# A change to a kernel

A Trainium2 kernel in Tile for eight cores. Each change is traced through the code before it is run; then its result is given, and at the end why.

## The inputs

From the reference program:

~~~python
kernel_name = 'mk_adaln_attn_ffn_d1_seqx_r8_fb44ea'
~~~

The reference program's inputs, by name, type and shape, before any split over the cores:

~~~text
x: bfloat16 [64, 32, 512]
cond_128: bfloat16 [64, 128]
fside_S_0: bfloat16 [32]
L0_cond_W0: bfloat16 [128, 128]
L0_cond_b0: bfloat16 [128]
L0_cond_W1: bfloat16 [128, 128]
L0_cond_b1: bfloat16 [128]
L0_cond_W2: bfloat16 [128, 8]
L0_cond_b2: bfloat16 [8]
L0_cond_weight: bfloat16 [8, 32, 32, 1]
L0_cond_bias_k: bfloat16 [8, 32]
L0_attn_Wq: bfloat16 [512, 512]
L0_attn_Wkv: bfloat16 [512, 32]
L0_attn_Wo: bfloat16 [512, 512]
L0_cond2_weight: bfloat16 [32, 8, 9]
L0_cond2_c_weight: bfloat16 [32, 128]
L0_ffn_W_org: bfloat16 [512, 512]
L0_ffn_lora_down: bfloat16 [8, 512, 64]
L0_ffn_lora_up: bfloat16 [8, 64, 512]
L0_ffn_lora_keys: bfloat16 [8, 128]
L0_ffn_Wq: bfloat16 [128, 512]
~~~

## The kernel

This version passes the check below.

~~~python
import ml_dtypes
import numpy as np
import concourse.bass as bass
from concourse import mybir
from concourse.libnrt import PhysicalAddress, logical_to_physical_core_id
from concourse.replica_groups import get_dma_mask_from_physical
BF = mybir.dt.bfloat16
FP = mybir.dt.float32
HF = mybir.dt.float16
ACTF = mybir.ActivationFunctionType
ALU = mybir.AluOpType
AX = mybir.AxisListType
ET = mybir.EngineType
def input_shard_spec():
    return {
        "x": (("core_a", "core_b", "hbm"), None, None),
        "cond_128": (("core_a", "core_b", "hbm"), None),
    }
def _const_tables():
    p = np.arange(128)
    a = np.zeros((128, 270), np.float32)
    a[:, 0:128] = np.eye(128)
    a[:, 128:132] = (p[:, None] // 32) == np.arange(4)[None, :]
    a[:, 132:136] = 0.25 * (((p[:, None] // 16) % 4) == np.arange(4)[None, :])
    a[:, 136:140] = ((p[:, None] % 32) // 8) == np.arange(4)[None, :]
    a[:, 140:142] = ((p[:, None] // 32) % 2) == np.arange(2)[None, :]
    a[:, 142:270] = (p[:, None] % 32) == (p[None, :] % 32)
    sel = np.zeros((8, 256), np.float32)
    for t in range(2):
        sel[:, 128 * t:128 + 128 * t] = np.arange(8)[:, None] == (4 * t + p[None, :] // 32)
    slopes = np.array([(2.0 ** (-0.25)) ** (i + 1) for i in range(32)], np.float32)
    q = np.arange(32)
    rel = (q[None, :] - q[:, None]).astype(np.float32)
    bias = slopes[None, :, None] * rel[:, None, :]
    bias = np.where((q[None, :] <= q[:, None])[:, None, :], bias, -1e30)
    hi = bias.astype(ml_dtypes.bfloat16)
    lo = np.where(bias > -1e29, bias - hi.astype(np.float32), 0.0)
    b = np.zeros((128, 512), np.float32)
    for j in range(2):
        hs = [8 * n + 4 * j + i for n in (0, 2, 1, 3) for i in range(4)]
        b[64 * j:64 * j + 32] = hi.astype(np.float32)[:, hs].reshape(32, 512)
        b[64 * j + 32:64 * j + 64] = lo[:, hs].reshape(32, 512)
    def split3(z):
        r = []
        for _ in range(3):
            w = z.astype(ml_dtypes.bfloat16).astype(np.float32)
            r.append(w)
            z = z - w
        return np.stack(r)
    c = np.zeros((70, 1152), np.float32)
    for gq in range(8):
        h = 8 * (0, 2, 1, 3)[gq % 4] + 4 * (gq // 4) + p // 32
        k = p % 32
        sl = slice(128 * gq, 128 * gq + 128)
        c[0:16, sl] = np.arange(16)[:, None] == (4 * (gq % 4) + p // 32)[None, :]
        c[32:64, sl] = q[:, None] == k[None, :]
        c[64:67, sl] = split3((slopes[h] * k).astype(np.float32))
        c[67:70, sl] = split3(-slopes[h])
    c[32:64, 1024:] = np.where(q[:, None] > (p % 32)[None, :], -1e30, 0.0)
    c[64:67, 1024:] = 1.0
    c[67:70, 1024:] = (p % 32)[None, :]
    return tuple(z.astype(ml_dtypes.bfloat16) for z in (a, b, sel, c))
def kernel(tc, ins, outs):
    nc = tc.nc
    v, s, g, t_, y_ = nc.vector, nc.scalar, nc.gpsimd, nc.tensor, nc.sync
    out = outs[0]
    ta, tb, ts, tl = _const_tables()
    ca_d = nc.inline_tensor(ta, name="const_a")
    cs_d = nc.inline_tensor(ts, name="const_s")
    cb_d = nc.inline_tensor(tb, name="const_b")
    cl_d = nc.inline_tensor(tl, name="const_l")
    with (
        tc.tile_pool(name="sb", bufs=1) as sb,
        tc.tile_pool(name="psum", bufs=1, space=bass.MemoryType.PSUM) as pp,
    ):
        def sbt(name, shape, dt=BF):
            return sb.tile(shape, dt, name=name, tag=name)
        def ps(t, shape=(128, 512), dt=FP):
            return pp.tile(list(shape), dt, name=f"w{t}", tag=f"w{t}", bufs=2)
        def ps2(t):
            return pp.tile([128, 1024], FP, name=f"S{t}", tag=f"S{t}", bufs=1)
        def bc(ap, dim, n):
            a = ap.unsqueeze(dim)
            sh = list(a.shape)
            sh[dim] = n
            return a.broadcast_to(sh)
        recv = [sbt("recv0", [128, 8, 512])] + [sbt(f"recv1{k}", [128, 8, 256]) for k in range(2)]
        osb = [sbt("osb0", [128, 512])] + [sbt(f"osb1{k}", [128, 256]) for k in range(2)]
        condT, cond = sbt("condT", [128, 8]), sbt("cond", [8, 128])
        W0, W1b, W2b = sbt("W0", [128, 128]), sbt("W1b", [128, 128]), sbt("W2b", [128, 8])
        W1, W2 = sbt("W1", [128, 128], FP), sbt("W2", [128, 8], FP)
        b0, b1, b2 = sbt("b0", [1, 128]), sbt("b1", [1, 128]), sbt("b2", [1, 8])
        ca, cb, csel = sbt("ca", [128, 270]), sbt("cb", [128, 512]), sbt("csel", [8, 256])
        cl = sbt("cl", [70, 1152])
        p32 = sbt("p32", [32, 465])
        x = [sbt(f"x{t}", [128, 512]) for t in range(2)]
        Wq, Wkv, Wo = sbt("Wq", [128, 4, 512]), sbt("Wkv", [128, 4, 32]), sbt("Wo", [128, 4, 512])
        Worg, down, up = sbt("Worg", [128, 4, 512]), sbt("down", [128, 8, 4, 64]), sbt("up", [128, 4, 512])
        Wqf, keys = sbt("Wqf", [128, 512]), sbt("keys", [8, 128])
        ones = sbt("ones", [128, 128])
        xp = [sbt(f"xp{t}", [128, 520]) for t in range(2)]
        ysr = [sbt(f"ysr{t}", [128, 4, 4, 32]) for t in range(2)]
        xr = ins["x"].rearrange("(t b) s h -> t (b s) h", t=2)
        dum = sbt("dum", [128, 1], FP)
        v.memset(dum[:], 0.0)
        v.memset(ones[:], 1.0)
        s.activation(dum[:], dum[:], ACTF.Gelu)
        y_.dma_start(out=condT[:], in_=ins["cond_128"].rearrange("b d -> d b"))
        y_.dma_start(out=W0[:], in_=ins["L0_cond_W0"][:, :])
        y_.dma_start(out=b0[:], in_=ins["L0_cond_b0"][:].unsqueeze(0))
        y_.dma_start(out=W1b[:], in_=ins["L0_cond_W1"][:, :])
        y_.dma_start(out=b1[:], in_=ins["L0_cond_b1"][:].unsqueeze(0))
        g.dma_start(out=W2b[:], in_=ins["L0_cond_W2"][:, :])
        g.dma_start(out=b2[:], in_=ins["L0_cond_b2"][:].unsqueeze(0))
        g.dma_start(out=p32[:, 256:264], in_=ins["L0_cond_bias_k"].rearrange("k o -> o k"))
        y_.dma_start(out=p32[:, 0:256].rearrange("o (k i) -> o k i", k=8),
                     in_=ins["L0_cond_weight"].rearrange("k o i one -> o k (i one)"))
        y_.dma_start(out=ca[:], in_=ca_d[:, :])
        y_.dma_start(out=x[0][:], in_=xr[0])
        y_.dma_start(out=Wkv[:], in_=ins["L0_attn_Wkv"].rearrange("(c p) n -> p c n", p=128))
        y_.dma_start(out=x[1][:], in_=xr[1])
        y_.dma_start(out=cb[:], in_=cb_d[:, :])
        y_.dma_start(out=Wq[:], in_=ins["L0_attn_Wq"].rearrange("(c p) n -> p c n", p=128))
        g.dma_start(out=p32[:, 264:336], in_=ins["L0_cond2_weight"].rearrange("o i t -> o (i t)"))
        g.dma_start(out=p32[:, 336:464], in_=ins["L0_cond2_c_weight"][:, :])
        g.dma_start(out=p32[:, 464:465], in_=ins["fside_S_0"][:].unsqueeze(1))
        g.dma_start(out=cl[:], in_=cl_d[:, :])
        y_.dma_start(out=Worg[:], in_=ins["L0_ffn_W_org"].rearrange("(c p) n -> p c n", p=128))
        g.dma_start(out=cond[:], in_=ins["cond_128"][:, :])
        g.dma_start(out=csel[:], in_=cs_d[:, :])
        g.dma_start(out=keys[:], in_=ins["L0_ffn_lora_keys"][:, :])
        wor = ins["L0_attn_Wo"].rearrange("(n m e) o -> n e m o", n=2, m=4)
        for n in range(2):
            y_.dma_start(out=Wo[64 * n:64 * n + 64], in_=wor[n])
        y_.dma_start(out=Wqf[:], in_=ins["L0_ffn_Wq"][:, :])
        y_.dma_start(out=down[:].rearrange("p e c r -> p e (c r)"),
                     in_=ins["L0_ffn_lora_down"].rearrange("e (p c) r -> p e (c r)", c=4))
        y_.dma_start(out=up[:], in_=ins["L0_ffn_lora_up"].rearrange("(ch e) r o -> (e r) ch o", e=2))
        ident = ca[:, 0:128]
        m4, m8, mg, m2 = ca[:, 128:132], ca[:, 132:136], ca[:, 136:140], ca[:, 140:142]
        ind = ca[:, 142:270]
        with tc.collective(replica_groups=[list(range(8))], shared_outs=[r[:] for r in recv], sems=3) as cc:
            p1 = ps(0)
            t_.matmul(p1[:, 0:8], lhsT=W0[:], rhs=condT[:], start=True, stop=False)
            t_.matmul(p1[:, 0:8], lhsT=b0[:], rhs=ones[0:1, 0:8], start=False, stop=True)
            h1 = sbt("h1", [128, 8], FP)
            s.activation(h1[:], p1[:, 0:8], ACTF.Gelu)
            v.tensor_copy(W1[:], W1b[:])
            v.tensor_copy(W2[:], W2b[:])
            p2 = ps(1)
            t_.matmul(p2[:, 0:8], lhsT=W1[:], rhs=h1[:], start=True, stop=False)
            t_.matmul(p2[:, 0:8], lhsT=b1[:], rhs=ones[0:1, 0:8], start=False, stop=True)
            h2r = sbt("h2r", [128, 8, 32], FP)
            s.activation(h2r[:], bc(p2[:, 0:8], 2, 32), ACTF.Gelu)
            s.activation(dum[:], dum[:], ACTF.Exp)
            p3 = ps(0)
            for t in range(2):
                t_.matmul(p3[:, 8 * t:8 * t + 8],
                          lhsT=h2r[:, 4 * t:4 * t + 4, :].rearrange("p b o -> p (b o)"), rhs=W2[:],
                          start=True, stop=False)
                t_.matmul(p3[:, 8 * t:8 * t + 8], lhsT=ones[0:1, :], rhs=b2[:], start=False, stop=True)
            prep = ps(1)
            t_.matmul(prep[:, 0:264], lhsT=ind[0:32], rhs=p32[:, 0:264], start=True, stop=True)
            lm = sbt("lm", [128, 2], FP)
            v.tensor_reduce(lm[:], p3[:, 0:16].rearrange("p (t k) -> p t k", t=2), AX.X, ALU.max, negate=True)
            att = sbt("att", [128, 2, 8], FP)
            ls = sbt("ls", [128, 2], FP)
            for t in range(2):
                s.activation(att[:, t, :], p3[:, 8 * t:8 * t + 8], ACTF.Exp, bias=lm[:, t:t + 1],
                             accum_out=ls[:, t:t + 1])
            prm = sbt("prm", [128, 264])
            v.tensor_copy(prm[:], prep[:, 0:264])
            lr = sbt("lr", [128, 2], FP)
            aggT, dagb, tmps = [], [], []
            for t, e in ((0, v), (1, g)):
                tmp = sbt(f"aggtmp{t}", [128, 8, 33], FP)
                e.tensor_tensor(tmp[:, :, 0:32], prm[:, 0:256].rearrange("p (k i) -> p k i", k=8),
                                bc(att[:, t, :], 2, 32), ALU.mult)
                e.tensor_tensor(tmp[:, :, 32], prm[:, 256:264], att[:, t, :], ALU.mult)
                tmps.append(tmp)
            for t in range(2):
                agg = sbt(f"agg{t}", [128, 33], FP)
                v.tensor_reduce(agg[:], tmps[t][:].rearrange("p k i -> p i k"), AX.X, ALU.add)
                if t == 0:
                    v.reciprocal(lr[:], ls[:])
                v.tensor_scalar(agg[:], agg[:], lr[:, t:t + 1], None, ALU.mult)
                agt = sbt(f"agt{t}", [128, 32], FP)
                v.transpose(agt[:], agg[:, 0:32])
                ab = sbt(f"aggT{t}", [128, 4, 32], HF)
                v.tensor_tensor(ab[:], bc(agt[:], 1, 4), bc(m4, 2, 32), ALU.mult)
                aggT.append(ab)
                db = sbt(f"dagb{t}", [128, 128], HF)
                s.activation(db[:], ident, ACTF.Copy, scale=agg[:, 32:33])
                dagb.append(db)
            WkR = sbt("WkR", [128, 4, 128])
            for c in range(4):
                g.tensor_copy(WkR[:, c, :].rearrange("p (h d) -> p h d", h=8), bc(Wkv[:, c, 0:16], 1, 8))
            Rm = [[sbt(f"Rm{t}{j}", [70, 128]) for j in range(2)] for t in range(2)]
            Vb = [sbt(f"Vb{t}", [128, 4, 68]) for t in range(2)]
            for t in range(2):
                g.tensor_copy(Vb[t][:, :, 64:68], bc(m4, 1, 4))
                for j in range(2):
                    g.tensor_copy(Rm[t][j][:], cl[:, 1024:1152])
            for t in range(2):
                g.memset(xp[t][:, 0:4], 0.0)
                g.memset(xp[t][:, 516:520], 0.0)
                g.memset(ysr[t][:], 0.0)
            S = [None, None]
            st = [dict(), dict()]
            def stage_sb(t):
                sp = ps2(t)
                for hf in range(2):
                    t_.matmul(sp[:, hf * 512:(hf + 1) * 512], lhsT=ind[64 * hf:64 * hf + 64],
                              rhs=cb[64 * hf:64 * hf + 64], start=True, stop=True, skip_group_check=True)
                S[t] = sp
            def stage_a(t):
                pcT = ps(t)
                for c in range(4):
                    cs_ = slice(c * 128, (c + 1) * 128)
                    t_.matmul(pcT[:, cs_], lhsT=x[t][:, cs_], rhs=aggT[t][:].rearrange("p b o -> p (b o)"),
                              start=True, stop=False)
                    t_.matmul(pcT[:, cs_], lhsT=ones[:], rhs=dagb[t][:], start=False, stop=True)
                cT = sbt(f"cT{t}", [128, 4, 128], HF)
                s.copy(cT[:, 0:2].rearrange("p c n -> p (c n)"), pcT[:, 0:256])
                v.tensor_copy(cT[:, 2:4].rearrange("p c n -> p (c n)"), pcT[:, 256:512])
                st[t]["cT"] = cT
            def stage_kv(t):
                cT = st[t]["cT"]
                pkv = ps(t)
                for c in range(4):
                    t_.matmul(pkv[:, 0:128], lhsT=WkR[:, c, :], rhs=cT[:, c, :],
                              start=(c == 0), stop=(c == 3))
                for c in range(4):
                    t_.matmul(pkv[:, 128:144], lhsT=cT[:, c, :], rhs=Wkv[:, c, 16:32], start=(c == 0), stop=(c == 3))
                Kb = sbt(f"Kb{t}", [128, 4, 4, 32], HF)
                v.tensor_tensor(Kb[:], bc(pkv[:, 0:128].rearrange("p (b k) -> p b k", b=4), 2, 4),
                                bc(bc(m8, 1, 4), 3, 32), ALU.mult)
                Ve = sbt(f"Ve{t}", [128, 4, 16], HF)
                v.tensor_tensor(Ve[:], bc(pkv[:, 128:144], 1, 4), bc(m4, 2, 16), ALU.mult)
                st[t].update(Ve=Ve, Kb=Kb)
            def stage_q(t):
                cT = st[t]["cT"]
                pq = ps(t)
                for i, n in enumerate((0, 2, 1, 3)):
                    for c in range(4):
                        t_.matmul(pq[:, i * 128:(i + 1) * 128], lhsT=Wq[:, c, n * 128:(n + 1) * 128],
                                  rhs=cT[:, c, :], start=(c == 0), stop=(c == 3))
                qT = sbt(f"qT{t}", [128, 4, 128], HF)
                s.copy(qT[:].rearrange("p c n -> p (c n)"), pq[:])
                st[t].update(qT=qT)
            def stage_v(t):
                pv = ps(t)
                t_.matmul(pv[:, 0:64], lhsT=ind, rhs=st[t]["Ve"][:].rearrange("p b d -> p (b d)"), start=True, stop=True)
                v.tensor_tensor(Vb[t][:, :, 0:64].rearrange("p b (h d) -> p b h d", h=4),
                                bc(pv[:, 0:64].rearrange("p (b d) -> p b d", b=4), 2, 4),
                                bc(bc(m4, 1, 4), 3, 16), ALU.mult)
            def stage_s(t):
                qT, Kb = st[t]["qT"], st[t]["Kb"]
                for n in range(4):
                    for hf in range(2):
                        for b in range(4):
                            o = hf * 512 + n * 128
                            t_.matmul(S[t][32 * b:32 * b + 32, o:o + 128],
                                      lhsT=qT[64 * hf:64 * hf + 64, n, 32 * b:32 * b + 32],
                                      rhs=Kb[64 * hf:64 * hf + 64, b].rearrange("p h k -> p (h k)"),
                                      start=False, stop=True, skip_group_check=True)
            def stage_stq(t):
                qT, Kb = st[t]["qT"], st[t]["Kb"]
                ST = [ps(t), ps(t)]
                for b in range(4):
                    for j in range(2):
                        t_.matmul(ST[j][:].rearrange("p (n q) -> p n q", n=4)[:, :, 32 * b:32 * b + 32],
                                  lhsT=Kb[64 * j:64 * j + 64, b].rearrange("p h k -> p (h k)"),
                                  rhs=qT[64 * j:64 * j + 64, :, 32 * b:32 * b + 32],
                                  start=(b == 0), stop=True, skip_group_check=True)
                st[t]["ST"] = ST
                st[t]["AT"] = [sbt(f"AT{t}{j}", [128, 4, 128]) for j in range(2)]
            def stage_max(t, j):
                mx = sbt(f"mx{t}{j}", [128, 16])
                s3 = S[t][:].rearrange("p (h k) -> p h k", h=32)
                with nc.allow_low_precision("row max rounded to bf16"):
                    v.tensor_reduce(mx[:], s3[:, 16 * j:16 * j + 16], AX.X, ALU.max, negate=True)
                st[t][f"mx{j}"] = mx
            def stage_mt(t, j):
                mx = st[t][f"mx{j}"]
                pm = S[t][:, 512 * j:512 * j + 64].bitcast(BF)
                t_.transpose(pm[0:16, 0:128], mx[:], ident)
                s.copy(Rm[t][j][0:16, :], pm[0:16, 0:128])
            def stage_exp(t, j):
                ST, AT = st[t]["ST"][j], st[t]["AT"][j]
                for k in range(4):
                    gq = 4 * j + k
                    t_.matmul(ST[:, 128 * k:128 * k + 128], lhsT=cl[:, 128 * gq:128 * gq + 128], rhs=Rm[t][j][:],
                              start=False, stop=True, skip_group_check=True)
                s.activation(AT[:].rearrange("p g n -> p (g n)"), ST[:], ACTF.Exp)
            def stage_av(t, j):
                AT = st[t]["AT"][j]
                if j == 0:
                    st[t]["pO"] = ps2(t)
                    st[t]["oT"] = sbt(f"oT{t}", [128, 4, 128])
                pO = st[t]["pO"]
                for k in range(4):
                    for b in range(4):
                        t_.matmul(pO[32 * b:32 * b + 32, 512 * j + 68 * k:512 * j + 68 * k + 68],
                                  lhsT=AT[:, k, 32 * b:32 * b + 32], rhs=Vb[t][:, b, :],
                                  start=True, stop=True, skip_group_check=True)
                po = pO[:, 512 * j:512 * j + 272].rearrange("p (g n) -> p g n", g=4)
                rD = sbt(f"rD{t}{j}", [128, 4, 4], FP)
                v.reciprocal(rD[:], po[:, :, 64:68])
                on = sbt(f"on{t}{j}", [128, 256])
                v.tensor_tensor(on[:].rearrange("p (g h d) -> p g h d", g=4, h=4),
                                po[:, :, 0:64].rearrange("p g (h d) -> p g h d", h=4), bc(rD[:], 3, 16), ALU.mult)
                st[t][f"on{j}"] = on
            def stage_ot(t, j):
                on, oT = st[t][f"on{j}"], st[t]["oT"]
                pt = ps(t, (128, 1024), BF)
                for k in range(2):
                    t_.transpose(pt[:, 128 * k:128 * k + 128], on[:, 128 * k:128 * k + 128], ident)
                s.copy(oT[:, j::2], pt[:, 0:256].rearrange("p (c n) -> p c n", c=2))
            def stage_o(t):
                oT = st[t]["oT"]
                px = ps(t)
                for c in (0, 2, 1, 3):
                    t_.matmul(px[:], lhsT=oT[:, c, :], rhs=Wo[:, c, :], start=(c == 0), stop=(c == 3))
                v.tensor_tensor(xp[t][:, 4:516], px[:], x[t][:], ALU.add)
            def stage_conv(t):
                yT = sbt(f"yT{t}", [128, 4, 128])
                py = ps2(t)
                for c in range(4):
                    for tt in range(-1, 9):
                        for r in range(2):
                            rs = slice(64 * r, 64 * r + 64)
                            o = py[:, 512 * r + 66 * c:512 * r + 66 * c + 66]
                            if tt < 0:
                                t_.matmul(o, lhsT=ones[rs, :], rhs=dctx[t][rs, :], start=True, stop=False)
                            else:
                                t_.matmul(o, lhsT=xp[t][rs, c + tt:c + tt + 509:4], rhs=Wc[rs, tt, :],
                                          start=False, stop=(tt == 8))
                for r in range(2):
                    pv = py[:, 512 * r:512 * r + 264].rearrange("p (c n) -> p c n", c=4)
                    v.tensor_copy(ysr[t][:, :, 2 * r:2 * r + 2, 0], pv[:, :, 64:66])
                    s.copy(yT[:, :, 64 * r:64 * r + 64], pv[:, :, 0:64])
                st[t]["yT"] = yT
            def stage_router(t):
                pl = ps(t)
                for c in range(4):
                    t_.matmul(pl[:, 0:8], lhsT=ysr[t][:, c].rearrange("p b o -> p (b o)"), rhs=G[:, c, :],
                              start=(c == 0), stop=(c == 3))
                rm = sbt(f"rm{t}", [128, 1], FP)
                v.tensor_reduce(rm[:], pl[:, 0:8], AX.X, ALU.max, negate=True)
                re = sbt(f"re{t}", [128, 8], FP)
                rsum = sbt(f"rsum{t}", [128, 1], FP)
                s.activation(re[:], pl[:, 0:8], ACTF.Exp, bias=rm[:], accum_out=rsum[:])
                rr = sbt(f"rr{t}", [128, 1], FP)
                v.reciprocal(rr[:], rsum[:])
                co = sbt(f"co{t}", [128, 8, 64])
                v.tensor_scalar(co[:], bc(re[:], 2, 64), rr[:], None, ALU.mult)
                st[t]["co"] = co
            def stage_h(t):
                yT = st[t]["yT"]
                ph = ps(t)
                for n in range(4):
                    for c in range(4):
                        t_.matmul(ph[:, n * 128:(n + 1) * 128],
                                  lhsT=downc[:, c, n * 128:(n + 1) * 128], rhs=yT[:, c, :],
                                  start=(c == 0), stop=(c == 3))
                st[t]["ph"] = ph
            def stage_hs(t):
                ph, co = st[t]["ph"], st[t]["co"]
                pC = ps(t)
                for c in range(4):
                    t_.matmul(pC[:, 4 * c:4 * c + 4], lhsT=co[:, 2 * c:2 * c + 2, :].rearrange("p e r -> p (e r)"),
                              rhs=ident[:, 0:128:32], start=True, stop=True)
                Cc = sbt(f"Cc{t}", [128, 16], FP)
                v.tensor_copy(Cc[:], pC[:, 0:16])
                hs = sbt(f"hs{t}", [128, 4, 128])
                v.tensor_tensor(hs[:].rearrange("p c (b n) -> p (c b) n", b=4),
                                ph[:].rearrange("p (cb n) -> p cb n", n=32), bc(Cc[:], 2, 32), ALU.mult)
                st[t]["hs"] = hs
            def stage_base(t):
                yT = st[t]["yT"]
                po = ps2(t)
                for c in range(4):
                    t_.matmul(po[:, 0:512], lhsT=yT[:, c, :], rhs=WoT[:, c, :], start=(c == 0), stop=(c == 3))
                st[t]["po"] = po
            def stage_out(t):
                po, hs = st[t]["po"], st[t]["hs"]
                pieces = [(0, 0, 512)] if t == 0 else [(1, 0, 256), (2, 256, 512)]
                for k, lo_, hi_ in pieces:
                    for c in range(4):
                        t_.matmul(po[:, lo_:hi_], lhsT=hs[:, c, :], rhs=up[:, c, lo_:hi_], start=False, stop=(c == 3),
                                  skip_group_check=True)
                    v.tensor_tensor(osb[k][:], po[:, lo_:hi_], xp[t][:, 4 + lo_:4 + hi_], ALU.add)
            def send(pieces, first):
                for arm in tc.SwitchCoreId([ET.Pool], n=128):
                    r = arm.logical % 8
                    root = logical_to_physical_core_id(arm.logical - r, arm.pa.node_id)
                    rpa = PhysicalAddress.from_phys(root)
                    for k in pieces:
                        if r != 0:
                            cc.remote_dma(recv[k][:, r], osb[k][:], pid=rpa.pnc, routing_id=rpa.rid,
                                          dma_engine_mask=get_dma_mask_from_physical(arm.pa.phys, root),
                                          remote_sem=cc.sems[k])
                        else:
                            if first and k == pieces[0]:
                                cc.wait_entry_barrier(synchronizes=[])
                            tot = sum(
                                bin(get_dma_mask_from_physical(
                                    logical_to_physical_core_id(arm.logical + q, arm.pa.node_id), arm.pa.phys)).count("1")
                                for q in range(1, 8))
                            cc.wait_inc(cc.sems[k], tot, acquire=[recv[k][:]])
            def prep_conv():
                prep2 = ps(1)
                t_.matmul(prep2[:, 0:201], lhsT=ind[0:32], rhs=p32[:, 264:465], start=True, stop=True)
                prm2 = sbt("prm2", [128, 201])
                s.copy(prm2[:], prep2[:, 0:201])
                E = sbt("convE", [128, 9, 4, 8])
                wv = prm2[:, 0:72].rearrange("p (i t) -> p t i", i=8)
                g.tensor_tensor(E[:], bc(wv, 2, 4), bc(bc(mg, 1, 9), 3, 8), ALU.mult)
                ETr = sbt("convET", [128, 9, 32])
                v.transpose(ETr[:].rearrange("p t o -> p (t o)"), E[:].rearrange("p t a b -> p (t a b)"))
                Wc = sbt("Wc", [128, 9, 66])
                g.tensor_tensor(Wc[:, :, 0:64].rearrange("p t (b o) -> p t b o", b=2), bc(ETr[:], 2, 2),
                                bc(bc(m2, 1, 9), 3, 32), ALU.mult)
                wsum = sbt("wsum", [128, 9], FP)
                v.tensor_reduce(wsum[:], ETr[:], AX.X, ALU.add)
                g.tensor_tensor(Wc[:, :, 64:66], bc(wsum[:], 2, 2), bc(m2, 1, 9), ALU.mult)
                return prm2, Wc
            def prep_ctx(t):
                pr = ps(t)
                t_.matmul(pr[:, 0:128], lhsT=csel[:, 128 * t:128 * t + 128], rhs=cond[:], start=True, stop=True)
                cj = sbt(f"cj{t}", [128, 128], FP)
                v.tensor_tensor(cj[:], pr[:, 0:128], prm2[:, 72:200], ALU.mult)
                cs = sbt(f"cs{t}", [128, 1], FP)
                v.tensor_reduce(cs[:], cj[:], AX.X, ALU.add)
                g.tensor_tensor(cs[:], cs[:], prm2[:, 200:201], ALU.add)
                dc = sbt(f"dctx{t}", [128, 66])
                for r in range(2):
                    rs = slice(64 * r, 64 * r + 64)
                    g.tensor_scalar(dc[rs, 0:64], ident[rs, rs], cs[rs], None, ALU.mult)
                g.tensor_scalar(dc[:, 64:66], m2, cs[:], None, ALU.mult)
                return dc
            def prep_router():
                pk = ps(1)
                t_.matmul(pk[:, 0:8], lhsT=keys[:], rhs=ident[0:8, 0:8], start=True, stop=True)
                kT = sbt("kT", [128, 8])
                s.copy(kT[:], pk[:, 0:8])
                pg = ps(1)
                for c in range(4):
                    t_.matmul(pg[:, 8 * c:8 * c + 8], lhsT=Wqf[:, c::4], rhs=kT[:], start=True, stop=True)
                G = sbt("G", [128, 4, 8])
                s.activation(G[:].rearrange("p c e -> p (c e)"), pg[:, 0:32], ACTF.Copy,
                             scale=float(1.0 / (32.0 * np.sqrt(128.0))))
                return G
            WoT = sbt("WoT", [128, 4, 512])
            def prep_wot(c, t, eng):
                pw = ps(t, (128, 1024), BF)
                for oc in range(4):
                    t_.transpose(pw[:, oc * 128:(oc + 1) * 128], Worg[:, oc, c::4], ident)
                eng(WoT[:, c, :], pw[:, 0:512])
            stage_a(0)
            stage_sb(0)
            stage_a(1)
            stage_kv(0)
            stage_sb(1)
            stage_q(0)
            stage_kv(1)
            stage_v(0)
            stage_s(0)
            stage_stq(0)
            stage_q(1)
            stage_max(0, 0)
            stage_v(1)
            stage_max(0, 1)
            stage_mt(0, 0)
            stage_s(1)
            stage_exp(0, 0)
            stage_mt(0, 1)
            stage_stq(1)
            stage_max(1, 0)
            stage_exp(0, 1)
            stage_max(1, 1)
            stage_av(0, 0)
            stage_mt(1, 0)
            stage_av(0, 1)
            stage_exp(1, 0)
            stage_mt(1, 1)
            stage_ot(0, 0)
            stage_exp(1, 1)
            stage_ot(0, 1)
            prm2, Wc = prep_conv()
            dctx = [prep_ctx(t) for t in range(2)]
            stage_av(1, 0)
            stage_o(0)
            prep_wot(0, 0, v.tensor_copy)
            stage_av(1, 1)
            G = prep_router()
            downc = sbt("downc", [128, 4, 512])
            for c in range(4):
                g.tensor_copy(downc[:, c, :].rearrange("p (e r) -> p e r", e=8), down[:, :, c, :])
            stage_ot(1, 0)
            prep_wot(1, 0, s.copy)
            stage_ot(1, 1)
            stage_conv(0)
            prep_wot(2, 0, s.copy)
            prep_wot(3, 0, s.copy)
            stage_o(1)
            stage_router(0)
            stage_h(0)
            stage_base(0)
            stage_conv(1)
            stage_hs(0)
            stage_out(0)
            send([0], True)
            stage_router(1)
            stage_h(1)
            stage_base(1)
            stage_hs(1)
            stage_out(1)
            send([1, 2], False)
        o4 = out.rearrange("(r t b) s h -> t (b s) r h", r=8, t=2)
        for arm in tc.SwitchCoreId([ET.SP], n=128):
            if arm.logical % 8 == 0:
                for k, t, lo_, hi_ in ((0, 0, 0, 512), (1, 1, 0, 256), (2, 1, 256, 512)):
                    y_.dma_start(out=o4[t][:, 0, lo_:hi_], in_=osb[k][:])
                    y_.dma_start(out=o4[t][:, 1:8, lo_:hi_], in_=recv[k][:, 1:8])
~~~

## The check

Each version is built for the chip and then run in the instruction-level simulator with its race detector on. The run must end, and the outputs must be finite and agree with the reference within bounds. A version can fail by a data race, a semaphore race, a deadlock, NaN or inf, wrong values, a read of memory that it has not written, or a refusal by the build. The simulator fills memory that was never written with NaN and refuses most reads of bytes that still belong to an earlier tile. Tile gives a tile its slot at its first write; tiles of one tag take their slots in the order in which the code first writes them, while other ready work may be reordered; a deadlock over slots is found when the kernel is built.

## Change 1, to the kernel above

~~~diff
--- before.py
+++ after.py
@@ -88,11 +88,11 @@
         osb = [sbt("osb0", [128, 512])] + [sbt(f"osb1{k}", [128, 256]) for k in range(2)]
         condT, cond = sbt("condT", [128, 8]), sbt("cond", [8, 128])
         W0, W1b, W2b = sbt("W0", [128, 128]), sbt("W1b", [128, 128]), sbt("W2b", [128, 8])
-        W1, W2 = sbt("W1", [128, 128], FP), sbt("W2", [128, 8], FP)
+        W2 = sbt("W2", [128, 8], FP)
         b0, b1, b2 = sbt("b0", [1, 128]), sbt("b1", [1, 128]), sbt("b2", [1, 8])
         ca, cb, csel = sbt("ca", [128, 270]), sbt("cb", [128, 512]), sbt("csel", [8, 256])
         cl = sbt("cl", [70, 1152])
-        p32 = sbt("p32", [32, 465])
+        p32, p32c = sbt("p32", [32, 8, 33]), sbt("p32c", [32, 201])
         x = [sbt(f"x{t}", [128, 512]) for t in range(2)]
         Wq, Wkv, Wo = sbt("Wq", [128, 4, 512]), sbt("Wkv", [128, 4, 32]), sbt("Wo", [128, 4, 512])
         Worg, down, up = sbt("Worg", [128, 4, 512]), sbt("down", [128, 8, 4, 64]), sbt("up", [128, 4, 512])
@@ -110,80 +110,85 @@
         y_.dma_start(out=b0[:], in_=ins["L0_cond_b0"][:].unsqueeze(0))
         y_.dma_start(out=W1b[:], in_=ins["L0_cond_W1"][:, :])
         y_.dma_start(out=b1[:], in_=ins["L0_cond_b1"][:].unsqueeze(0))
-        g.dma_start(out=W2b[:], in_=ins["L0_cond_W2"][:, :])
-        g.dma_start(out=b2[:], in_=ins["L0_cond_b2"][:].unsqueeze(0))
-        g.dma_start(out=p32[:, 256:264], in_=ins["L0_cond_bias_k"].rearrange("k o -> o k"))
-        y_.dma_start(out=p32[:, 0:256].rearrange("o (k i) -> o k i", k=8),
-                     in_=ins["L0_cond_weight"].rearrange("k o i one -> o k (i one)"))
+        y_.dma_start(out=p32[:, :, 0:32], in_=ins["L0_cond_weight"].rearrange("k o i one -> o k (i one)"))
         y_.dma_start(out=ca[:], in_=ca_d[:, :])
         y_.dma_start(out=x[0][:], in_=xr[0])
         y_.dma_start(out=Wkv[:], in_=ins["L0_attn_Wkv"].rearrange("(c p) n -> p c n", p=128))
         y_.dma_start(out=x[1][:], in_=xr[1])
         y_.dma_start(out=cb[:], in_=cb_d[:, :])
         y_.dma_start(out=Wq[:], in_=ins["L0_attn_Wq"].rearrange("(c p) n -> p c n", p=128))
-        g.dma_start(out=p32[:, 264:336], in_=ins["L0_cond2_weight"].rearrange("o i t -> o (i t)"))
-        g.dma_start(out=p32[:, 336:464], in_=ins["L0_cond2_c_weight"][:, :])
-        g.dma_start(out=p32[:, 464:465], in_=ins["fside_S_0"][:].unsqueeze(1))
-        g.dma_start(out=cl[:], in_=cl_d[:, :])
-        y_.dma_start(out=Worg[:], in_=ins["L0_ffn_W_org"].rearrange("(c p) n -> p c n", p=128))
-        g.dma_start(out=cond[:], in_=ins["cond_128"][:, :])
-        g.dma_start(out=csel[:], in_=cs_d[:, :])
-        g.dma_start(out=keys[:], in_=ins["L0_ffn_lora_keys"][:, :])
+        y_.dma_start(out=cl[:], in_=cl_d[:, :])
         wor = ins["L0_attn_Wo"].rearrange("(n m e) o -> n e m o", n=2, m=4)
         for n in range(2):
             y_.dma_start(out=Wo[64 * n:64 * n + 64], in_=wor[n])
-        y_.dma_start(out=Wqf[:], in_=ins["L0_ffn_Wq"][:, :])
+        y_.dma_start(out=Worg[:], in_=ins["L0_ffn_W_org"].rearrange("(c p) n -> p c n", p=128))
         y_.dma_start(out=down[:].rearrange("p e c r -> p e (c r)"),
                      in_=ins["L0_ffn_lora_down"].rearrange("e (p c) r -> p e (c r)", c=4))
+        y_.dma_start(out=Wqf[:], in_=ins["L0_ffn_Wq"][:, :])
         y_.dma_start(out=up[:], in_=ins["L0_ffn_lora_up"].rearrange("(ch e) r o -> (e r) ch o", e=2))
+        g.dma_start(out=W2b[:], in_=ins["L0_cond_W2"][:, :])
+        g.dma_start(out=b2[:], in_=ins["L0_cond_b2"][:].unsqueeze(0))
+        g.dma_start(out=csel[:], in_=cs_d[:, :])
+        g.dma_start(out=p32[:, :, 32], in_=ins["L0_cond_bias_k"].rearrange("k o -> o k"))
+        g.dma_start(out=p32c[:, 0:72], in_=ins["L0_cond2_weight"].rearrange("o i t -> o (i t)"))
+        g.dma_start(out=p32c[:, 72:200], in_=ins["L0_cond2_c_weight"][:, :])
+        g.dma_start(out=p32c[:, 200:201], in_=ins["fside_S_0"][:].unsqueeze(1))
+        g.dma_start(out=cond[:], in_=ins["cond_128"][:, :])
         ident = ca[:, 0:128]
         m4, m8, mg, m2 = ca[:, 128:132], ca[:, 132:136], ca[:, 136:140], ca[:, 140:142]
         ind = ca[:, 142:270]
-        with tc.collective(replica_groups=[list(range(8))], shared_outs=[r[:] for r in recv], sems=3) as cc:
+        with (
+            tc.collective(replica_groups=[list(range(8))], shared_outs=[r[:] for r in recv], sems=3) as cc,
+            tc.manual_schedule(engines={ET.PE, ET.Activation, ET.DVE, ET.Pool}),
+        ):
+            warm = ps2(1)
+            def spin(n):
+                for _ in range(n):
+                    t_.matmul(warm[:, 0:128], lhsT=ones[:], rhs=ones[:], start=True, stop=True)
+            spin(20)
             p1 = ps(0)
             t_.matmul(p1[:, 0:8], lhsT=W0[:], rhs=condT[:], start=True, stop=False)
             t_.matmul(p1[:, 0:8], lhsT=b0[:], rhs=ones[0:1, 0:8], start=False, stop=True)
-            h1 = sbt("h1", [128, 8], FP)
+            h1, h1h, h1l = sbt("h1", [128, 8], FP), sbt("h1h", [128, 8]), sbt("h1l", [128, 8])
+            s.activation(h1h[:], p1[:, 0:8], ACTF.Gelu)
             s.activation(h1[:], p1[:, 0:8], ACTF.Gelu)
-            v.tensor_copy(W1[:], W1b[:])
+            v.tensor_tensor(h1l[:], h1[:], h1h[:], ALU.subtract)
+            spin(5)
+            p2 = ps(1)
+            t_.matmul(p2[:, 0:8], lhsT=b1[:], rhs=ones[0:1, 0:8], start=True, stop=False)
+            t_.matmul(p2[:, 0:8], lhsT=W1b[:], rhs=h1h[:], start=False, stop=False)
+            t_.matmul(p2[:, 0:8], lhsT=W1b[:], rhs=h1l[:], start=False, stop=True)
+            h2 = sbt("h2", [128, 8], FP)
+            s.activation(h2[:], p2[:, 0:8], ACTF.Gelu)
+            s.activation(dum[:], h2[:, 0:1], ACTF.Exp)
             v.tensor_copy(W2[:], W2b[:])
-            p2 = ps(1)
-            t_.matmul(p2[:, 0:8], lhsT=W1[:], rhs=h1[:], start=True, stop=False)
-            t_.matmul(p2[:, 0:8], lhsT=b1[:], rhs=ones[0:1, 0:8], start=False, stop=True)
-            h2r = sbt("h2r", [128, 8, 32], FP)
-            s.activation(h2r[:], bc(p2[:, 0:8], 2, 32), ACTF.Gelu)
-            s.activation(dum[:], dum[:], ACTF.Exp)
+            spin(3)
             p3 = ps(0)
+            t_.matmul(p3[0:8, 0:8], lhsT=h2[:], rhs=W2[:], start=True, stop=False)
+            t_.matmul(p3[0:8, 0:8], lhsT=ones[0:1, 0:8], rhs=b2[:], start=False, stop=True)
+            lm = sbt("lm", [8, 1], FP)
+            v.tensor_reduce(lm[:], p3[0:8, 0:8], AX.X, ALU.max, negate=True)
+            att, ls, lr = sbt("att", [8, 8], FP), sbt("ls", [8, 1], FP), sbt("lr", [8, 1], FP)
+            att16 = sbt("att16", [8, 8], HF)
+            s.activation(att[:], p3[0:8, 0:8], ACTF.Exp, bias=lm[:], accum_out=ls[:])
+            prep = ps(1)
+            t_.matmul(prep[:, 0:264], lhsT=ind[0:32], rhs=p32[:].rearrange("p k i -> p (k i)"), start=True, stop=True)
+            prm = sbt("prm", [128, 8, 33])
+            s.copy(prm[:].rearrange("p k i -> p (k i)"), prep[:, 0:264])
+            v.reciprocal(lr[:], ls[:])
+            v.tensor_scalar(att16[:], att[:], lr[:], None, ALU.mult)
+            spin(8)
+            patt = ps(0)
             for t in range(2):
-                t_.matmul(p3[:, 8 * t:8 * t + 8],
-                          lhsT=h2r[:, 4 * t:4 * t + 4, :].rearrange("p b o -> p (b o)"), rhs=W2[:],
-                          start=True, stop=False)
-                t_.matmul(p3[:, 8 * t:8 * t + 8], lhsT=ones[0:1, :], rhs=b2[:], start=False, stop=True)
-            prep = ps(1)
-            t_.matmul(prep[:, 0:264], lhsT=ind[0:32], rhs=p32[:, 0:264], start=True, stop=True)
-            lm = sbt("lm", [128, 2], FP)
-            v.tensor_reduce(lm[:], p3[:, 0:16].rearrange("p (t k) -> p t k", t=2), AX.X, ALU.max, negate=True)
-            att = sbt("att", [128, 2, 8], FP)
-            ls = sbt("ls", [128, 2], FP)
+                t_.matmul(patt[:, 8 * t:8 * t + 8], lhsT=csel[:, 128 * t:128 * t + 128], rhs=att16[:],
+                          start=True, stop=True)
+            spin(12)
+            aggT, dagb = [], []
             for t in range(2):
-                s.activation(att[:, t, :], p3[:, 8 * t:8 * t + 8], ACTF.Exp, bias=lm[:, t:t + 1],
-                             accum_out=ls[:, t:t + 1])
-            prm = sbt("prm", [128, 264])
-            v.tensor_copy(prm[:], prep[:, 0:264])
-            lr = sbt("lr", [128, 2], FP)
-            aggT, dagb, tmps = [], [], []
-            for t, e in ((0, v), (1, g)):
                 tmp = sbt(f"aggtmp{t}", [128, 8, 33], FP)
-                e.tensor_tensor(tmp[:, :, 0:32], prm[:, 0:256].rearrange("p (k i) -> p k i", k=8),
-                                bc(att[:, t, :], 2, 32), ALU.mult)
-                e.tensor_tensor(tmp[:, :, 32], prm[:, 256:264], att[:, t, :], ALU.mult)
-                tmps.append(tmp)
-            for t in range(2):
+                v.tensor_tensor(tmp[:], prm[:], bc(patt[:, 8 * t:8 * t + 8], 2, 33), ALU.mult)
                 agg = sbt(f"agg{t}", [128, 33], FP)
-                v.tensor_reduce(agg[:], tmps[t][:].rearrange("p k i -> p i k"), AX.X, ALU.add)
-                if t == 0:
-                    v.reciprocal(lr[:], ls[:])
-                v.tensor_scalar(agg[:], agg[:], lr[:, t:t + 1], None, ALU.mult)
+                v.tensor_reduce(agg[:], tmp[:].rearrange("p k i -> p i k"), AX.X, ALU.add)
                 agt = sbt(f"agt{t}", [128, 32], FP)
                 v.transpose(agt[:], agg[:, 0:32])
                 ab = sbt(f"aggT{t}", [128, 4, 32], HF)
@@ -199,12 +204,15 @@
             Vb = [sbt(f"Vb{t}", [128, 4, 68]) for t in range(2)]
             for t in range(2):
                 g.tensor_copy(Vb[t][:, :, 64:68], bc(m4, 1, 4))
-                for j in range(2):
-                    g.tensor_copy(Rm[t][j][:], cl[:, 1024:1152])
-            for t in range(2):
                 g.memset(xp[t][:, 0:4], 0.0)
                 g.memset(xp[t][:, 516:520], 0.0)
-                g.memset(ysr[t][:], 0.0)
+            g.dma_start(out=keys[:], in_=ins["L0_ffn_lora_keys"][:, :])
+            def prep_pool():
+                for t in range(2):
+                    for j in range(2):
+                        g.tensor_copy(Rm[t][j][:], cl[:, 1024:1152])
+                for t in range(2):
+                    g.memset(ysr[t][:], 0.0)
             S = [None, None]
             st = [dict(), dict()]
             def stage_sb(t):
@@ -218,11 +226,15 @@
                 for c in range(4):
                     cs_ = slice(c * 128, (c + 1) * 128)
                     t_.matmul(pcT[:, cs_], lhsT=x[t][:, cs_], rhs=aggT[t][:].rearrange("p b o -> p (b o)"),
-                              start=True, stop=False)
-                    t_.matmul(pcT[:, cs_], lhsT=ones[:], rhs=dagb[t][:], start=False, stop=True)
+                              start=(c == 0), stop=True, skip_group_check=True)
+                t_.matmul(pcT[:].rearrange("p (c n) -> p c n", c=4), lhsT=ones[:], rhs=bc(dagb[t][:], 1, 4),
+                          start=False, stop=True, skip_group_check=True)
                 cT = sbt(f"cT{t}", [128, 4, 128], HF)
                 s.copy(cT[:, 0:2].rearrange("p c n -> p (c n)"), pcT[:, 0:256])
-                v.tensor_copy(cT[:, 2:4].rearrange("p c n -> p (c n)"), pcT[:, 256:512])
+                if t == 0:
+                    s.copy(cT[:, 2:4].rearrange("p c n -> p (c n)"), pcT[:, 256:512])
+                else:
+                    v.tensor_copy(cT[:, 2:4].rearrange("p c n -> p (c n)"), pcT[:, 256:512])
                 st[t]["cT"] = cT
             def stage_kv(t):
                 cT = st[t]["cT"]
@@ -409,63 +421,71 @@
                                     logical_to_physical_core_id(arm.logical + q, arm.pa.node_id), arm.pa.phys)).count("1")
                                 for q in range(1, 8))
                             cc.wait_inc(cc.sems[k], tot, acquire=[recv[k][:]])
-            def prep_conv():
-                prep2 = ps(1)
-                t_.matmul(prep2[:, 0:201], lhsT=ind[0:32], rhs=p32[:, 264:465], start=True, stop=True)
-                prm2 = sbt("prm2", [128, 201])
-                s.copy(prm2[:], prep2[:, 0:201])
-                E = sbt("convE", [128, 9, 4, 8])
+            pmisc = None
+            prm2 = sbt("prm2", [128, 201])
+            ETr, Wc = sbt("convET", [128, 9, 32]), sbt("Wc", [128, 9, 66])
+            E = sbt("convE", [128, 9, 4, 8])
+            wsum = sbt("wsum", [128, 9], FP)
+            dctx = [sbt(f"dctx{t}", [128, 66]) for t in range(2)]
+            cs = [sbt(f"cs{t}", [128, 1], FP) for t in range(2)]
+            def prep_conv_a():
+                pm = ps(1)
+                t_.matmul(pm[:, 0:201], lhsT=ind[0:32], rhs=p32c[:], start=True, stop=True)
+                for t in range(2):
+                    t_.matmul(pm[:, 256 + 128 * t:384 + 128 * t], lhsT=csel[:, 128 * t:128 * t + 128], rhs=cond[:],
+                              start=True, stop=True)
+                s.copy(prm2[:], pm[:, 0:201])
                 wv = prm2[:, 0:72].rearrange("p (i t) -> p t i", i=8)
                 g.tensor_tensor(E[:], bc(wv, 2, 4), bc(bc(mg, 1, 9), 3, 8), ALU.mult)
-                ETr = sbt("convET", [128, 9, 32])
+                return pm
+            def prep_conv_b():
                 v.transpose(ETr[:].rearrange("p t o -> p (t o)"), E[:].rearrange("p t a b -> p (t a b)"))
-                Wc = sbt("Wc", [128, 9, 66])
                 g.tensor_tensor(Wc[:, :, 0:64].rearrange("p t (b o) -> p t b o", b=2), bc(ETr[:], 2, 2),
                                 bc(bc(m2, 1, 9), 3, 32), ALU.mult)
-                wsum = sbt("wsum", [128, 9], FP)
+            def prep_conv_c():
                 v.tensor_reduce(wsum[:], ETr[:], AX.X, ALU.add)
                 g.tensor_tensor(Wc[:, :, 64:66], bc(wsum[:], 2, 2), bc(m2, 1, 9), ALU.mult)
-                return prm2, Wc
             def prep_ctx(t):
-                pr = ps(t)
-                t_.matmul(pr[:, 0:128], lhsT=csel[:, 128 * t:128 * t + 128], rhs=cond[:], start=True, stop=True)
                 cj = sbt(f"cj{t}", [128, 128], FP)
-                v.tensor_tensor(cj[:], pr[:, 0:128], prm2[:, 72:200], ALU.mult)
-                cs = sbt(f"cs{t}", [128, 1], FP)
-                v.tensor_reduce(cs[:], cj[:], AX.X, ALU.add)
-                g.tensor_tensor(cs[:], cs[:], prm2[:, 200:201], ALU.add)
-                dc = sbt(f"dctx{t}", [128, 66])
+                v.tensor_tensor(cj[:], pmisc[:, 256 + 128 * t:384 + 128 * t], prm2[:, 72:200], ALU.mult)
+                v.tensor_reduce(cs[t][:], cj[:], AX.X, ALU.add)
+            def prep_dctx(t):
+                g.tensor_tensor(cs[t][:], cs[t][:], prm2[:, 200:201], ALU.add)
                 for r in range(2):
                     rs = slice(64 * r, 64 * r + 64)
-                    g.tensor_scalar(dc[rs, 0:64], ident[rs, rs], cs[rs], None, ALU.mult)
-                g.tensor_scalar(dc[:, 64:66], m2, cs[:], None, ALU.mult)
-                return dc
-            def prep_router():
-                pk = ps(1)
+                    g.tensor_scalar(dctx[t][rs, 0:64], ident[rs, rs], cs[t][rs], None, ALU.mult)
+                g.tensor_scalar(dctx[t][:, 64:66], m2, cs[t][:], None, ALU.mult)
+            G = sbt("G", [128, 4, 8])
+            def prep_router(t):
+                pk = ps(t)
                 t_.matmul(pk[:, 0:8], lhsT=keys[:], rhs=ident[0:8, 0:8], start=True, stop=True)
                 kT = sbt("kT", [128, 8])
                 s.copy(kT[:], pk[:, 0:8])
-                pg = ps(1)
-                for c in range(4):
-                    t_.matmul(pg[:, 8 * c:8 * c + 8], lhsT=Wqf[:, c::4], rhs=kT[:], start=True, stop=True)
-                G = sbt("G", [128, 4, 8])
-                s.activation(G[:].rearrange("p c e -> p (c e)"), pg[:, 0:32], ACTF.Copy,
+                for c in range(4):
+                    t_.matmul(pk[:, 64 + 8 * c:72 + 8 * c], lhsT=Wqf[:, c::4], rhs=kT[:], start=True, stop=True)
+                s.activation(G[:].rearrange("p c e -> p (c e)"), pk[:, 64:96], ACTF.Copy,
                              scale=float(1.0 / (32.0 * np.sqrt(128.0))))
-                return G
             WoT = sbt("WoT", [128, 4, 512])
-            def prep_wot(c, t, eng):
-                pw = ps(t, (128, 1024), BF)
+            downc = sbt("downc", [128, 4, 512])
+            def prep_wot_t(c):
+                if c == 0:
+                    st[0]["pw"] = pp.tile([128, 4, 512], BF, name="S0", tag="S0", bufs=1)
+                pw = st[0]["pw"]
                 for oc in range(4):
-                    t_.transpose(pw[:, oc * 128:(oc + 1) * 128], Worg[:, oc, c::4], ident)
-                eng(WoT[:, c, :], pw[:, 0:512])
+                    t_.transpose(pw[:, c, oc * 128:(oc + 1) * 128], Worg[:, oc, c::4], ident)
+            def prep_wot_e(c, eng):
+                eng(WoT[:, c, :], st[0]["pw"][:, c, :])
             stage_a(0)
             stage_sb(0)
             stage_a(1)
+            pmisc = prep_conv_a()
             stage_kv(0)
             stage_sb(1)
             stage_q(0)
             stage_kv(1)
             stage_v(0)
+            prep_pool()
+            prep_conv_b()
             stage_s(0)
             stage_stq(0)
             stage_q(1)
@@ -480,40 +500,45 @@
             stage_max(1, 0)
             stage_exp(0, 1)
             stage_max(1, 1)
+            stage_mt(1, 0)
             stage_av(0, 0)
-            stage_mt(1, 0)
+            stage_exp(1, 0)
             stage_av(0, 1)
-            stage_exp(1, 0)
             stage_mt(1, 1)
             stage_ot(0, 0)
             stage_exp(1, 1)
+            stage_av(1, 0)
             stage_ot(0, 1)
-            prm2, Wc = prep_conv()
-            dctx = [prep_ctx(t) for t in range(2)]
-            stage_av(1, 0)
-            stage_o(0)
-            prep_wot(0, 0, v.tensor_copy)
-            stage_av(1, 1)
-            G = prep_router()
-            downc = sbt("downc", [128, 4, 512])
+            for t in range(2):
+                prep_ctx(t)
+                prep_dctx(t)
+            prep_conv_c()
             for c in range(4):
                 g.tensor_copy(downc[:, c, :].rearrange("p (e r) -> p e r", e=8), down[:, :, c, :])
+            prep_wot_t(0)
+            prep_wot_t(1)
+            stage_o(0)
+            stage_av(1, 1)
             stage_ot(1, 0)
-            prep_wot(1, 0, s.copy)
+            prep_wot_t(2)
+            prep_wot_t(3)
+            prep_wot_e(0, s.copy)
+            prep_wot_e(1, s.copy)
             stage_ot(1, 1)
+            prep_wot_e(2, s.copy)
+            prep_wot_e(3, s.copy)
+            stage_o(1)
+            prep_router(0)
             stage_conv(0)
-            prep_wot(2, 0, s.copy)
-            prep_wot(3, 0, s.copy)
-            stage_o(1)
             stage_router(0)
             stage_h(0)
+            stage_conv(1)
             stage_base(0)
-            stage_conv(1)
             stage_hs(0)
+            stage_router(1)
+            stage_h(1)
             stage_out(0)
             send([0], True)
-            stage_router(1)
-            stage_h(1)
             stage_base(1)
             stage_hs(1)
             stage_out(1)
~~~

### Trace

1. The diff, in order.
 - W1 goes; `p32` becomes [32, 8, 33] and `p32c` [32, 201] is added. DMAs are reordered and split between the two.
 - `tc.manual_schedule(engines={ET.PE, ET.Activation, ET.DVE, ET.Pool})` is added around the body.
 - `warm` is a `ps2(1)` tile (tag S1) with `spin(n)` matmuls.
 - The conditioning chain uses `h1h`/`h1l`, an [8, 8] softmax, and `patt` through `csel`.
 - Pool fills of `Rm` and `ysr` move into `prep_pool`; the `keys` DMA moves.
 - `stage_a` uses one start per bank and one broadcast `dagb` matmul.
 - `prep_conv` splits into a, b, c. `prep_conv_a` makes `pm = ps(1)`, kept as `pmisc` and read by `prep_ctx`.
 - `prep_router` takes one tile; `prep_wot` uses a tag S0 tile for four transposes each.
 - The stage order changes, with `prep_conv_a` before `stage_kv(0)` and `prep_ctx` after `stage_ot(0, 1)`.

2. Does every new input have a writer under its name? `p32[:, :, 0:32]` and `p32[:, :, 32]` are both loaded, giving 8 × 33 = 264 columns for `prep`. `p32c` gets 0:72, 72:200 and 200:201, which is all 201. `csel` is loaded before `patt` uses it. These close on the printed DMAs.

3. Are the new conditioning operands legal and equal in value? `h1h` is the bf16 Gelu and `h1l` the remainder, so `W1b` times both sums to nearly the fp32 product. `p3[0:8, 0:8]` is `h2.T @ W2` plus `b2`: batch on partitions, keys in columns. `csel` column p of half t selects batch 4t + p // 32, so `patt` gives partition p its batch's normalised weights. The product reads `prm` from SBUF and `patt` from PSUM, one PSUM tensor input, within the limit for VectorE in the Trainium skill's page "PSUM — Partial Sum Buffer". This closes.

4. Does `stage_a` lose partial sums? At c = 0, start clears the whole bank's bits and writes columns 0:128. At c = 1, 2, 3, start is False, the columns' bits are clear, so the matmul overwrites. The last matmul covers 4 × 128 = 512 columns with bits set, so it adds. The same page of the Trainium skill describes exactly this idiom, first_mm on the first matmul only. Closed.

5. Is tag S1 sound with `warm`? `warm` has only PE writers, all before `stage_sb(1)`, which writes the next S1 tile. Then `S[1]`, `pO` for t = 1 after `stage_mt(1, 1)`, `py`, and `po` follow, each after its predecessor's readers in code order. Tag S0 runs S, pO, pw, py, po: `pw` is first written after `stage_av(0, 1)` and its readers, and `prep_wot_e(3, ...)` precedes `stage_conv(0)`. Both tags advance.

6. Tag w1 has two slots: `tag=f"w{t}", bufs=2`. The tiles in code order are `p2`, `prep`, `pcT`(1), `pm`, `pkv`(1), `pq`(1), `pv`(1), then two from `ST = [ps(t), ps(t)]` in `stage_stq(1)`, then `pt` tiles and later ones.

7. When does `pm` end? Writers are the three matmuls in `prep_conv_a`. Readers are `s.copy(prm2[:], pm[:, 0:201])` there, and `v.tensor_tensor(cj[:], pmisc[:, 256 + 128 * t:384 + 128 * t], ...)` in `prep_ctx(0)` and `prep_ctx(1)`. The last reads are therefore on DVE, placed after `stage_ot(0, 1)`. The name binding is fine: `pmisc = prep_conv_a()` rebinds the variable that `prep_ctx` reads when called.

8. Run tag w1 with those lifetimes. `pcT`(1) takes one slot, `pm` the other. `pkv`(1) takes the slot `pcT`(1) frees after the two copies into `cT`. `pq`(1) takes it after `Kb` and `Ve` are formed; `pv`(1) after the `qT` copy; `ST[0]` after the `Vb` product. Up to here one free slot suffices, if slots come from whichever is free.

9. `ST[1]` is first written at b = 0, j = 1 of `stage_stq(1)`. `ST[0]` is live until `stage_exp(1, 0)`, and `pm` until `prep_ctx(1)`. Both slots are held, so PE waits there. Can either be released? `ST[0]` needs more `stage_stq` matmuls and the `stage_exp(1, 0)` matmuls, which are later on PE. So only `pm` can free a slot.

10. Can DVE reach the `cj` products while PE waits? With DVE named in `tc.manual_schedule`, its order is taken as the code's. Between `stage_stq(1)` and `prep_ctx` in that order stand the `stage_max(1, ...)` reductions, then the DVE work of `stage_av(0, 0)`, `stage_av(0, 1)` and `stage_av(1, 0)`. `v.reciprocal(rD[:], po[:, :, 64:68])` in `stage_av(0, 0)` needs matmuls into `pO` that PE issues after `stage_stq(1)`. PE is also in the set, so they cannot pass the blocked matmul.

11. The cycle is closed: PE at `ST[1]` waits for release of `pm`; that release waits for `cj` on DVE; DVE is held at the `stage_av(0, 0)` reciprocal; that waits for PE matmuls behind `ST[1]`. If the slots rotated strictly instead, `pq`(1) would already want the slot of `pm`, and its matmuls precede all of these too, so the same cycle would form earlier.

12. Was the cycle present before? Formerly `prep2` and `pr` were made and consumed within `prep_conv` and `prep_ctx`, after both `ST` tiles of t = 1 were read, and no manual order was given. The long hold of `pm` is new.

13. The t = 0 side: `stage_stq(0)` takes two w0 slots after `pv`(0) is read, and no w0 tile spans it. `ph`(0) is held until `stage_hs(0)`, with only `pC` added beside it, so two slots serve. No fault here.

14. Weighing: steps 2 to 5 and 13 show no certain fault in values, reads or operands. Step 11 is independent of timing provided the manual order pins DVE and PE, which the changed code asks for. A freedom to hoist `cj` on DVE would avoid it. The forecast is a slot deadlock over tag w1, found when the kernel is built.

Verdict before the run: it deadlocks (chance of passing: 5 in 100).

### Result

The version deadlocked.

~~~text
concourse.bass_interp.DeadlockException: Deadlock detected!
Tile w1_505 (needed by I-507, InstMatmult from kernel.py::284) is waiting for a slot of tag 'w1' (without tag= or offset=, a tile's tag is its name) of pool 'psum' (bufs=2); all of that tag's slots are held by w1_328, w1_504.
If the tiles on a line above must be live at the same time, raise bufs= for their tag or give some of them another tag.
Core 0, ins I-508, InstMatmult from kernel.py::284 deadlocked waiting for instruction I-507, InstMatmult from kernel.py::284 to start in instruction I-508
Core 0, ins I-509, InstMatmult from kernel.py::284 deadlocked waiting for instruction I-508, InstMatmult from kernel.py::284 to start in instruction I-509
Core 0, ins I-512, InstMatmult from kernel.py::284 deadlocked waiting for instruction I-510, InstMatmult from kernels/tile_own_c
~~~

## Trying a fix

Step 11 found the cycle: w1_505 is ST[1] of stage_stq(1), wanted by I-507; w1_504 is ST[0] and w1_328 is pm. I-508 and I-509 queue behind. The message's last line is cut. The cj reads must precede stage_stq(1) in DVE order.

~~~diff
--- before.py
+++ after.py
@@ -487,4 +487,6 @@
             prep_pool()
             prep_conv_b()
+            for t in range(2):
+                prep_ctx(t)
             stage_s(0)
             stage_stq(0)
@@ -511,5 +513,4 @@
             stage_ot(0, 1)
             for t in range(2):
-                prep_ctx(t)
                 prep_dctx(t)
             prep_conv_c()
~~~

Both cj reads now come after prm2 and pm are formed and before stage_stq(1), so ST[1] can take the slot of pm without any later PE work. The earlier w1 tiles need only the other slot. The dctx work stays where it was, on data already reduced. Tags w0, S0 and S1 keep two, one and one slots in sound order. What remains is a fault the deadlock hid, in the sends under the manual order or in rounding through att16. Chance of passing: 82 in 100.

The patched version produced NaN or inf.

~~~text
concourse.bass_interp.WorkerFailure: Worker process crashed during simulation: 1 (exit code 1), 2 (exit code 1), 3 (exit code 1), 4 (exit code 1), 5 (exit code 1), 6 (exit code 1), 7 (exit code 1)
Worker 1 raised bass_rust.NonfiniteError: dt.float32@h2_211_set:[[8, 128], [1, 1]]_acted has 1 nonfinite elements, 0.78125%
(The other workers' errors are in this exception's `raised`, and on stderr.)
~~~

### A second try, on top of the first

The first try's cause held: the build ends, the slot deadlock is gone, and a fault that it hid shows. The message names h2 with pattern [[8, 128], [1, 1]]: 128 partitions, one column. Only `s.activation(dum[:], h2[:, 0:1], ACTF.Exp)` reads h2 so; the matmul reads all 8 columns. One bad element of 128 is 0.78125%. The change replaced `dum[:]` by `h2[:, 0:1]` there. h2 is an unbounded Gelu output, and Exp without a subtracted maximum likely overflows fp32 above about 88; the suffix `_acted` likely marks the function's result. The other Exps subtract a maximum. A bounded input repairs it: `dum` holds Gelu(0) = 0, so Exp gives 1. The manual order on Activation already keeps this call after the h2 Gelu, so reading h2 is unnecessary.

~~~diff
--- before.py
+++ after.py
@@ -161,5 +161,5 @@
             h2 = sbt("h2", [128, 8], FP)
             s.activation(h2[:], p2[:, 0:8], ACTF.Gelu)
-            s.activation(dum[:], h2[:, 0:1], ACTF.Exp)
+            s.activation(dum[:], dum[:], ACTF.Exp)
             v.tensor_copy(W2[:], W2b[:])
             spin(3)
~~~

The dummy Exp now takes zero and writes one, as before the change, and nothing reads dum afterwards. The Activation order is the code's, so the call stays between the h2 Gelu and the softmax Exp. No slot or dependency between engines is added. The run stopped early in the conditioning chain, so everything behind it is still untested: values through att16, sends under the manual order, and races. By the trace these look sound. Chance of passing: 86 in 100.

The patched version passed the check.

The pass confirms both mends together, though no run tested the `dum[:]` line without the moved products; nothing was run on a chip. The deadlock is cured. The DVE products now stand early in DVE order, and the dummy Exp no longer depends on `h2`. The first try's "must precede stage_stq(1) in DVE order" is too strong: by the trace's cycle, a place ahead of the `stage_av(0, 0)` reciprocal would do.

## Why change 1 failed

A tile keeps its slot until its last access is done (for `pm`, its last reader), and an engine named in `tc.manual_schedule` reaches that access only in written order. The two-slot limit is in `bufs=2`; the fixed order is a reading of the call that the deadlock agrees with. Before the change, `prep2` and `pr` were made and consumed inside `prep_conv` and `prep_ctx`, after `stage_exp(1, 1)`, with no manual order.

The second fault has another rule: the check refuses an activation's nonfinite result even in scratch that no output depends on. An activation issued only for its function therefore needs an input whose result is finite. Before the change the dummy Exp took `dum`, which `v.memset(dum[:], 0.0)` and Gelu had left at zero. With `h2` it took data whose size nothing bounds. That Exp overflowed there is the likely reading, and the pass after restoring `dum[:]` agrees with it. Nothing reads `dum` after that Exp, so this second mend changes no output: it only removes a value that the check refuses.

On a chip. The build stops while the instructions are being ordered, so no program exists and nothing reaches a chip.

The trace in hindsight. Steps 9 to 11 decided the first result, and they hold. Step 10's "its order is taken as the code's" was an assumption about `tc.manual_schedule`, and the deadlock agrees with it. Step 11's rotating alternative is out: strict rotation would have stopped at `pq` for t = 1, yet the build got as far as the two `ST` tiles. Step 3 weighed the new conditioning operands but not the dummy Exp that the change fed from `h2`; the deadlock hid that fault until the first patch. In the patched version `cj` is formed before `stage_s(0)`, so `pm` is free before `ST[1]` asks for a slot.

To carry over. When a change moves a PSUM tile's writers earlier but leaves its last readers late, under a fixed engine order, count the slots of its tag at every point between, above all where a stage takes two tiles of that tag at once. Check scratch results too: a dummy activation needs an input that keeps it finite.
